# A change to a kernel

A Trainium2 kernel in Tile for eight cores. Each change is traced through the code before it is run; then its result is given, and at the end why.

## The inputs

From the reference program:

~~~python
kernel_name = 'mk_seq_postln_d1_jaxref_r2_29f903'
_drawn_inputs = setup_float32
def setup_float32(seed: int=0):
    np.random.seed(seed)
    _w = jnp.asarray
    def _L0_attn_setup():
        import jax, jax.numpy as jnp
        import numpy as np
        B, S, D = (8, 2048, 512)
        H, DK, DV, L = (8, 64, 64, 128)
        key = jax.random.key(0)
        ks = jax.random.split(key, 6)
        x = jax.random.normal(ks[0], (B, S, D), dtype=jnp.float32)
        sd = 1.0 / np.sqrt(D)
        Wq = jax.random.normal(ks[1], (D, H * DK), dtype=jnp.float32) * sd
        Wk = jax.random.normal(ks[2], (D, H * DK), dtype=jnp.float32) * sd
        Wv = jax.random.normal(ks[3], (D, H * DV), dtype=jnp.float32) * sd
        betas = jax.random.normal(ks[4], (1, H, 1, DV), dtype=jnp.float32)
        Wo = jax.random.normal(ks[5], (H * DV, D), dtype=jnp.float32) * (1.0 / np.sqrt(H * DV))
        return {'x': x, 'Wq': Wq, 'Wk': Wk, 'Wv': Wv, 'betas': betas, 'Wo': Wo}
    _L0_attn_in = _L0_attn_setup()
    def _L0_ffn_setup():
        import jax, jax.numpy as jnp
        import numpy as np
        EPS = 1e-05
        def _quantize(W):
            gamma = jnp.mean(jnp.abs(W))
            return jnp.clip(jnp.round(W / (gamma + EPS)), -1.0, 1.0)
        key = jax.random.key(0)
        k_x, k_w1, k_b1, k_w2, k_b2 = jax.random.split(key, 5)
        n_embd = 512
        d_ff = 4 * n_embd
        B, S = (4, 2048)
        bound1 = 1.0 / np.sqrt(n_embd)
        bound2 = 1.0 / np.sqrt(d_ff)
        x = jax.random.normal(k_x, (B, S, n_embd), dtype=jnp.float32)
        W1 = jax.random.uniform(k_w1, (d_ff, n_embd), jnp.float32, -bound1, bound1)
        b1 = jax.random.uniform(k_b1, (d_ff,), jnp.float32, -bound1, bound1)
        W2 = jax.random.uniform(k_w2, (n_embd, d_ff), jnp.float32, -bound2, bound2)
        b2 = jax.random.uniform(k_b2, (n_embd,), jnp.float32, -bound2, bound2)
        return {'x': x, 'W1': W1, 'b1': b1, 'W2': W2, 'b2': b2}
    _L0_ffn_in = _L0_ffn_setup()
    _d = {'L0_attn_x': _L0_attn_in['x'], 'L0_attn_Wq': _L0_attn_in['Wq'], 'L0_attn_Wk': _L0_attn_in['Wk'], 'L0_attn_Wv': _L0_attn_in['Wv'], 'L0_attn_betas': _L0_attn_in['betas'], 'L0_attn_Wo': _L0_attn_in['Wo'], 'L0_ffn_W1': _L0_ffn_in['W1'], 'L0_ffn_b1': _L0_ffn_in['b1'], 'L0_ffn_W2': _L0_ffn_in['W2'], 'L0_ffn_b2': _L0_ffn_in['b2']}
    _x0 = _d['L0_attn_x']
    _d['L0_attn_x'] = jax.random.normal(jax.random.fold_in(jax.random.key(0), 1), (8, 1024, 512), dtype=_x0.dtype)
    del _x0
    return _d
def setup_float32(seed=0):
    import zlib
    import numpy as np
    out = dict(_drawn_inputs(seed))
    spreads = {}
    factors = {'L0_ffn_b1': 43.484, 'L0_ffn_b2': 64.0}
    for name, (base, spread) in spreads.items():
        noise = np.random.default_rng([zlib.crc32(name.encode()), seed]).standard_normal(out[name].shape)
        drawn = base * np.exp(spread * noise) if base else spread * noise
        out[name] = jnp.asarray(drawn.astype(out[name].dtype))
    for name, factor in factors.items():
        out[name] = (out[name] * factor).astype(out[name].dtype)
    return out
def setup_inputs():
    return {k: jnp.asarray(v).astype(jnp.bfloat16) for k, v in setup_float32(0).items()}
~~~

## The kernel

This version passes the check below.

~~~python
from concourse import bass, mybir
from concourse.masks import make_identity
from concourse.libnrt import PhysicalAddress, logical_to_physical_core_id
from concourse.replica_groups import get_dma_mask_from_physical
BF = mybir.dt.bfloat16
F32 = mybir.dt.float32
ALU = mybir.AluOpType
ACT = mybir.ActivationFunctionType
AX = mybir.AxisListType
ENG = mybir.EngineType
GROUPS = [list(range(8))]
MESH = ("core_a", "core_b", "hbm")
EPS = 1e-5
def input_shard_spec():
    return {
        "L0_attn_x": (MESH, None, None),
        "L0_ffn_W1": (MESH, None),
        "L0_ffn_W2": (None, MESH),
    }
def kernel(tc, ins, outs):
    nc = tc.nc
    x, out = ins["L0_attn_x"], outs[0]
    W1, W2 = ins["L0_ffn_W1"], ins["L0_ffn_W2"]
    b1, b2, betas = ins["L0_ffn_b1"], ins["L0_ffn_b2"], ins["L0_attn_betas"]
    NCH, D, NH = 8, 512, 8
    from contextlib import ExitStack
    with ExitStack() as es:
        const = es.enter_context(tc.sbuf_pool(name="const", bufs=1))
        work = es.enter_context(tc.sbuf_pool(name="work", bufs=2))
        stat = es.enter_context(tc.sbuf_pool(name="stat", bufs=4))
        dram = es.enter_context(tc.tile_pool(name="dram", bufs=1, space=bass.MemoryType.DRAM))
        ps = es.enter_context(tc.psum_pool(name="ps", bufs=1))
        def mm_ps():
            return ps.tile([128, 512], F32, name="mm", bufs=5)
        def tr_ps():
            t = ps.tile([128, 4, 128], BF, name="tr", bufs=2)
            return t
        nc.scalar.preload_act_table_set("natural_log_exp_and_others")
        xn = const.tile([128, NCH, D], BF, name="xn")
        xr = x.rearrange("o (c p) d -> p (o c) d", p=128)
        w1s = const.tile([128, 2, 512], BF, name="w1s")
        w2s = const.tile([128, 4, 256], BF, name="w2s")
        wq = const.tile([128, 4, 512], BF, name="wq")
        wk = const.tile([128, 4, 512], BF, name="wk")
        wv = const.tile([128, 4, 512], BF, name="wv")
        wo = const.tile([128, 4, 512], BF, name="wo")
        for i in range(2):
            nc.sync.dma_start(out=xn[:, 2 * i:2 * i + 2, :], in_=xr[:, 2 * i:2 * i + 2, :])
        for w, nm in ((wk, "Wk"), (wq, "Wq")):
            for i in range(2):
                sl = slice(i * 256, i * 256 + 256)
                nc.sync.dma_start(out=w[:, :, sl], in_=ins["L0_attn_" + nm].rearrange("(k p) n -> p k n", p=128)[:, :, sl])
        gb = const.tile([128, 8, 64], BF, name="gb")
        gpb = const.tile([128, 4, 64], BF, name="gpb")
        b1n = const.tile([16, 128], BF, name="b1n")
        b2b = const.tile([128, 512], BF, name="b2b")
        bet = betas.rearrange("o h l d -> (o l) h d")
        bet2 = betas.rearrange("o (j q) l d -> (o l) q j d", q=2)
        nc.sync.dma_start(out=wv[:], in_=ins["L0_attn_Wv"].rearrange("(k p) n -> p k n", p=128))
        nc.sync.dma_start(out=w1s[:], in_=W1.rearrange("(t p) d -> p t d", p=128))
        nc.sync.dma_start(out=w2s[:], in_=W2.rearrange("(t p) f -> p t f", p=128))
        nc.sync.dma_start(out=gb[:], in_=bet.to_broadcast([128, 8, 64]))
        nc.sync.dma_start(out=gpb[0:64], in_=bet2[:, 0].to_broadcast([64, 4, 64]))
        nc.sync.dma_start(out=gpb[64:128], in_=bet2[:, 1].to_broadcast([64, 4, 64]))
        nc.sync.dma_start(out=xn[:, 4:8, :], in_=xr[:, 4:8, :])
        nc.sync.dma_start(out=wo[:], in_=ins["L0_attn_Wo"].rearrange("(k p) n -> p k n", p=128))
        nc.sync.dma_start(out=b1n[:], in_=b1.rearrange("(t p) -> t p", p=128))
        nc.sync.dma_start(out=b2b[:], in_=b2.rearrange("(o d) -> o d", o=1).to_broadcast([128, 512]))
        wz = const.tile([128, 512], BF, name="wz")
        nc.vector.memset(wz[:], 0.0)
        ident = const.tile([128, 128], BF, name="ident")
        make_identity(nc, ident[:])
        ones = const.tile([128, 128], F32, name="ones")
        nc.vector.memset(ones[:], 1.0)
        sel = const.tile([128, 4, 128], BF, name="sel")
        for q in range(2):
            r = slice(q * 64, q * 64 + 4)
            nc.vector.tensor_copy(out=sel[r], in_=ident[r, r].unsqueeze(2).to_broadcast([4, 4, 128]))
        mneg = [const.tile([128, 68], BF, name=f"mneg{i}") for i in range(2)]
        vb = [const.tile([128, 8, 65], BF, name=f"vb{i}") for i in range(3)]
        v2b = [const.tile([128, 8, 65], BF, name=f"v2b{i}") for i in range(3)]
        for t in mneg:
            nc.gpsimd.memset(t[:], 0.0)
        for t in vb + v2b:
            nc.gpsimd.memset(t[:, :, 64:65], 1.0)
        z0l = const.tile([1, 128], BF, name="z0l")
        nc.vector.memset(z0l[:], 1.0)
        z0r = const.tile([1, 4, 65], BF, name="z0r")
        nc.vector.memset(z0r[:], 0.0)
        nc.vector.memset(z0r[:, :, 64:65], 1.0 / 64)
        epst = const.tile([128, 1], F32, name="epst")
        nc.vector.memset(epst[:], EPS)
        gd = const.tile([128, 8, 64], BF, name="gd")
        gm = const.tile([128, 4, 65], F32, name="gm")
        nc.gpsimd.memset(gm[:], 1.0)
        def sigm(dst, b, sgn, name):
            n = list(b.shape)
            e = work.tile(n, F32, name=name, bufs=1)
            nc.vector.scalar_tensor_tensor(out=e[:], in0=b, scalar=-1.0, in1=b, op0=ALU.mult, op1=ALU.min)
            nc.scalar.activation(e[:], e[:], ACT.Exp)
            nc.scalar.activation(e[:], e[:], ACT.Ln, bias=1.0)
            m = work.tile(n, F32, name="r1")
            nc.vector.tensor_scalar(out=m[:], in0=b, scalar1=-sgn, scalar2=0.0, op0=ALU.mult, op1=ALU.max)
            nc.vector.tensor_tensor(out=e[:], in0=e[:], in1=m[:], op=ALU.add)
            nc.scalar.activation(dst, e[:], ACT.Exp, scale=-1.0)
        asum = const.tile([128, 2], F32, name="asum")
        asall = const.tile([128, 8, 2], F32, name="asall")
        wraw = const.tile([128, 2, 8, 128], BF, name="wraw")
        wqt = const.tile([128, 2, 1024], BF, name="wqt")
        wall = [const.tile([128, 8, 1024], BF, name=f"wall{i}") for i in range(2)]
        w1t = wall[0][:].rearrange("p r (c f) -> p r c f", c=4)
        w2t = wall[1][:].rearrange("p r (t d) -> p (r t) d", t=2)
        b1c = const.tile([128, 16], F32, name="b1c")
        def wprep_sums():
            nc.vector.tensor_reduce(out=asum[:, 0:1], in_=w1s[:], axis=AX.XY, op=ALU.add, apply_absolute_value=True)
            nc.vector.tensor_reduce(out=asum[:, 1:2], in_=w2s[:], axis=AX.XY, op=ALU.add, apply_absolute_value=True)
            with tc.collective(replica_groups=GROUPS, shared_outs=[asall[:]], sems=1) as cc:
                inc = cc.remote_dma_broadcast_einops(asall[:], asum[:], remote_sem=cc.sems[0], repeat="R p f -> S p R f")
                cc.wait_inc(cc.sems[0], inc, acquire=[asall[:]])
        def wprep_xpose(m, g):
            tp = tr_ps()
            for j in range(4):
                k = g * 4 + j
                if m == 0:
                    dc, ft = k // 2, k % 2
                    src = w1s[:, ft, dc * 128:(dc + 1) * 128]
                else:
                    ft, dc = k // 4, k % 4
                    src = w2s[:, dc, ft * 128:(ft + 1) * 128]
                nc.tensor.transpose(tp[:, j, :], src, ident[:])
            nc.scalar.copy(out=wraw[:, m, g * 4:g * 4 + 4, :], in_=tp[:])
        def wprep_quant():
            s2 = const.tile([128, 2], F32, name="s2")
            nc.vector.tensor_reduce(out=s2[:], in_=asall[:].rearrange("p r k -> p k r"), axis=AX.X, op=ALU.add)
            gps = mm_ps()
            nc.tensor.matmul(gps[:, 0:2], lhsT=ones[:], rhs=s2[:], start=True, stop=True)
            thr = const.tile([128, 2, 2], F32, name="thr")
            nc.vector.tensor_scalar(out=thr[:, 0, :], in0=gps[:, 0:2], scalar1=0.5 / (2048 * 512), scalar2=0.5 * EPS, op0=ALU.mult, op1=ALU.add)
            nc.vector.tensor_scalar(out=thr[:, 1, :], in0=thr[:, 0, :], scalar1=-1.0, scalar2=None, op0=ALU.mult)
            for m in range(2):
                src = wraw[:, m].rearrange("p a b -> p (a b)")
                ta = work.tile([128, 1024], BF, name="ta", bufs=1)
                nc.vector.tensor_scalar(out=ta[:], in0=src, scalar1=thr[:, 0, m:m + 1], scalar2=None, op0=ALU.is_gt)
                tb = work.tile([128, 1024], BF, name="tb", bufs=1)
                nc.vector.tensor_scalar(out=tb[:], in0=src, scalar1=thr[:, 1, m:m + 1], scalar2=None, op0=ALU.is_lt)
                nc.vector.tensor_tensor(out=wqt[:, m, :], in0=ta[:], in1=tb[:], op=ALU.subtract)
                with tc.collective(replica_groups=GROUPS, shared_outs=[wall[m][:]], sems=1) as cc:
                    inc = cc.remote_dma_broadcast_einops(wall[m][:], wqt[:, m, :], remote_sem=cc.sems[0], repeat="R p f -> S p R f")
                    cc.wait_inc(cc.sems[0], inc, acquire=[wall[m][:]])
            b1p = tr_ps()
            nc.tensor.transpose(b1p[:, 0, 0:16], b1n[:], ident[0:16, 0:16])
            nc.vector.tensor_copy(out=b1c[:], in_=b1p[:, 0, 0:16])
        xT = const.tile([128, 4, 1024], BF, name="xT")
        qT = [const.tile([128, 4, 512], BF, name=f"qT{i}") for i in range(2)]
        kT = [const.tile([128, 4, 512], BF, name=f"kT{i}") for i in range(2)]
        y = const.tile([128, NCH, 512], BF, name="y")
        yT = const.tile([128, 4, 1024], BF, name="yT")
        memp = ps.tile([128, 4, 65], F32, name="memp")
        def layernorm(pre, dst, on_act):
            st = stat.tile([128, 6], F32, name="bst")
            nc.vector.bn_stats(out=st[:], in_=pre)
            mv = stat.tile([128, 2], F32, name="bmv")
            nc.vector.bn_aggr(out=mv[:], in_=st[:])
            rs = stat.tile([128, 1], F32, name="brs")
            nc.scalar.activation(rs[:], mv[:, 1:2], ACT.Ln, bias=epst[:])
            nc.scalar.activation(rs[:], rs[:], ACT.Exp, scale=-0.5)
            if on_act:
                nm = stat.tile([128, 1], F32, name="bnm")
                nc.vector.tensor_scalar(out=nm[:], in0=mv[:, 0:1], scalar1=rs[:, 0:1], scalar2=-1.0, op0=ALU.mult, op1=ALU.mult)
                nc.scalar.activation(dst, pre, ACT.Identity, bias=nm[:], scale=rs[:])
            else:
                nc.vector.tensor_scalar(out=dst, in0=pre, scalar1=mv[:, 0:1], scalar2=rs[:, 0:1], op0=ALU.subtract, op1=ALU.mult)
        sqs, sks = [None] * 2, [None] * 2
        def xpose(c):
            tp = tr_ps()
            for k in range(4):
                nc.tensor.transpose(tp[:, k, :], xn[:, c, k * 128:(k + 1) * 128], ident[:])
            nc.scalar.copy(out=xT[:, :, c * 128:(c + 1) * 128], in_=tp[:])
        def project(half, which, pr):
            hs = slice(half * 512, half * 512 + 512)
            w, dst, sdst = (wk, kT[half], sks[half]) if which else (wq, qT[half], sqs[half])
            p = mm_ps()
            for k in range(4):
                nc.tensor.matmul(p[:], lhsT=w[:, k, pr * 128:(pr + 1) * 128], rhs=xT[:, k, hs], start=k == 0, stop=k == 3)
            nc.scalar.copy(out=dst[:, pr, :], in_=p[:])
            e = work.tile([128, 512], BF, name="elu")
            nc.vector.tensor_scalar(out=e[:], in0=dst[:, pr, :], scalar1=0.0, scalar2=None, op0=ALU.min)
            nc.scalar.activation(e[:], e[:], ACT.Exp)
            nc.vector.scalar_tensor_tensor(out=sdst[:, pr, :], in0=dst[:, pr, :], scalar=1.0, in1=e[:], op0=ALU.add, op1=ALU.max)
        mem_prev = [None]
        class Chunk:
            pass
        def at_scores(k):
            c, half, cs = k.c, k.c // 4, k.cs
            k.mn = mneg[c % 2]
            S = [mm_ps() for q in range(2)]
            for pr in range(4):
                for q in range(2):
                    r = slice(q * 64, q * 64 + 64)
                    nc.tensor.matmul(S[q][:, pr * 128:pr * 128 + 128], lhsT=qT[half][r, pr, cs], rhs=kT[half][r, pr, cs], start=True, stop=True)
            for q in range(2):
                nc.vector.tensor_reduce(out=k.mn[:, q * 64:q * 64 + 4], in_=S[q][:].rearrange("p (a b) -> p a b", a=4), axis=AX.X, op=ALU.max, negate=True)
        def at_values(k):
            c = k.c
            p = mm_ps()
            for j in range(4):
                nc.tensor.matmul(p[:], lhsT=xT[:, j, c * 128:c * 128 + 128], rhs=wv[:, j, :], start=j == 0, stop=j == 3)
            k.v, k.v2 = vb[c % 3], v2b[c % 3]
            nc.scalar.copy(out=k.v[:, :, 0:64], in_=p[:].rearrange("p (h d) -> p h d", h=8))
            nc.gpsimd.tensor_tensor(out=k.v2[:, :, 0:64], in0=k.v[:, :, 0:64], in1=gd[:], op=ALU.mult)
        def at_maxt(k):
            tp = tr_ps()
            nc.tensor.transpose(tp[0:68, 0, :], k.mn[:], ident[:])
            k.mT = work.tile([68, 128], BF, name="mT")
            nc.vector.tensor_copy(out=k.mT[:], in_=tp[0:68, 0, :])
        def at_skt(k):
            if k.c == NCH - 1:
                return
            skT = sks[k.c // 4]
            tp = tr_ps()
            for pr in range(4):
                nc.tensor.transpose(tp[:, pr, :], skT[:, pr, k.cs], ident[:])
            k.sk = work.tile([128, 512], BF, name="sk")
            nc.vector.tensor_copy(out=k.sk[:], in_=tp[:].rearrange("p a b -> p (a b)"))
        def at_probs(k):
            half, cs = k.c // 4, k.cs
            ST = [mm_ps() for q in range(2)]
            for pr in range(4):
                for q in range(2):
                    r = slice(q * 64, q * 64 + 64)
                    nc.tensor.matmul(ST[q][:, pr * 128:pr * 128 + 128], lhsT=kT[half][r, pr, cs], rhs=qT[half][r, pr, cs], start=pr == 0, stop=False, skip_group_check=True)
            for pr in range(4):
                for q in range(2):
                    r = slice(q * 64, q * 64 + 4)
                    nc.tensor.matmul(ST[q][:, pr * 128:pr * 128 + 128], lhsT=sel[r, pr, :], rhs=k.mT[r, :], start=False, stop=True, skip_group_check=True)
            k.PT = work.tile([128, 2, 512], BF, name="PT")
            for q in range(2):
                nc.scalar.activation(k.PT[:, q, :], ST[q][:], ACT.Exp, scale=0.125)
        def normed(dst, ps2, stname):
            for q in range(2):
                a3 = ps2[q][:, 0:260].rearrange("p (a b) -> p a b", b=65)
                ra = stat.tile([128, 4], F32, name=stname)
                nc.vector.reciprocal(out=ra[:], in_=a3[:, :, 64])
                nc.vector.tensor_tensor(out=dst[:, :, q, :], in0=a3[:, :, 0:64], in1=ra[:].unsqueeze(2).to_broadcast([128, 4, 64]), op=ALU.mult)
        def at_read(k):
            if k.c == 0:
                return
            mem = mem_prev[0]
            k.tA = work.tile([128, 4, 2, 64], BF, name="tA")
            A = [mm_ps() for q in range(2)]
            for pr in range(4):
                for q in range(2):
                    r = slice(q * 64, q * 64 + 64)
                    nc.tensor.matmul(A[q][:, pr * 65:pr * 65 + 65], lhsT=sqs[k.c // 4][r, pr, k.cs], rhs=mem[r, pr, :], start=True, stop=True)
            normed(k.tA, A, "ra")
        def at_write(k):
            if k.c == NCH - 1:
                return
            if k.c == 0:
                nc.tensor.matmul(memp[:].rearrange("p a b -> p (a b)"), lhsT=z0l[:], rhs=z0r[:].rearrange("p a b -> p (a b)"), start=True, stop=False, skip_group_check=True)
            for pr in range(4):
                for q in range(2):
                    h = 2 * pr + q
                    nc.tensor.matmul(memp[q * 64:q * 64 + 64, pr, :], lhsT=k.sk[:, h * 64:h * 64 + 64], rhs=k.v[:, h, :], start=False, stop=False, skip_group_check=True)
            mem = work.tile([128, 4, 65], BF, name="mem")
            nc.vector.tensor_tensor(out=mem[:], in0=memp[:], in1=gm[:], op=ALU.mult)
            mem_prev[0] = mem
        def at_local(k):
            B = [mm_ps() for q in range(2)]
            tB = work.tile([128, 4, 2, 64], BF, name="tB")
            for q in range(2):
                for pr in range(4):
                    nc.tensor.matmul(B[q][:, pr * 65:pr * 65 + 65], lhsT=k.PT[:, q, pr * 128:pr * 128 + 128], rhs=k.v2[:, 2 * pr + q, :], start=True, stop=True)
            normed(tB, B, "rb")
            k.att = tB
            if k.c > 0:
                k.att = work.tile([128, 4, 2, 64], BF, name="att")
                nc.vector.tensor_tensor(out=k.att[:], in0=k.tA[:], in1=tB[:], op=ALU.add)
        def at_attt(k):
            tp = tr_ps()
            for pr in range(4):
                nc.tensor.transpose(tp[:, pr, :], k.att[:, pr].rearrange("p q d -> p (q d)"), ident[:])
            k.aT = work.tile([128, 4, 128], BF, name="aT")
            nc.scalar.copy(out=k.aT[:], in_=tp[:])
        def at_out(k):
            p = mm_ps()
            nc.tensor.matmul(p[:], lhsT=ident[:], rhs=xn[:, k.c, :], start=True, stop=False)
            for pr in range(4):
                nc.tensor.matmul(p[:], lhsT=k.aT[:, pr, :], rhs=wo[:, pr, :], start=False, stop=pr == 3)
            layernorm(p[:], y[:, k.c, :], True)
        def at_yt(k):
            tp = tr_ps()
            for j in range(4):
                nc.tensor.transpose(tp[:, j, :], y[:, k.c, j * 128:(j + 1) * 128], ident[:])
            nc.scalar.copy(out=yT[:, :, k.c * 128:k.c * 128 + 128], in_=tp[:])
        FG = [(0, 2), (2, 6), (6, 8)]
        hts = {}
        def ffn1(g, ft):
            c0, c1 = FG[g]
            n = (c1 - c0) * 128
            if ft == 0:
                hts[g] = work.tile([128, 16, 512], BF, name="hT")
            hT = hts[g]
            p = mm_ps()
            for j in range(4):
                nc.tensor.matmul(p[:, 0:n], lhsT=w1t[:, ft // 2, j, (ft % 2) * 128:(ft % 2) * 128 + 128], rhs=yT[:, j, c0 * 128:c1 * 128], start=j == 0, stop=j == 3)
            if ft % 2 == 0:
                nc.scalar.activation(hT[:, ft, 0:n], p[:, 0:n], ACT.Relu, bias=b1c[:, ft:ft + 1])
            else:
                nc.vector.tensor_scalar(out=hT[:, ft, 0:n], in0=p[:, 0:n], scalar1=b1c[:, ft:ft + 1], scalar2=0.0, op0=ALU.add, op1=ALU.max)
        f2 = {}
        def ffn2(c, part):
            g = [i for i, (a, b) in enumerate(FG) if a <= c < b][0]
            cs = slice((c - FG[g][0]) * 128, (c - FG[g][0]) * 128 + 128)
            hT = hts[g]
            if part == 0:
                yb = work.tile([128, 512], BF, name="yb")
                nc.gpsimd.tensor_tensor(out=yb[:], in0=y[:, c, :], in1=b2b[:], op=ALU.add)
                f2[c] = mm_ps()
                f2[c, 1] = yb
            p = f2[c]
            for ft in range(part * 4, part * 4 + 4):
                nc.tensor.matmul(p[:], lhsT=hT[:, ft, cs], rhs=w2t[:, ft, :], start=ft == 0, stop=False)
            if part < 3:
                return
            nc.tensor.matmul(p[:], lhsT=ident[:], rhs=f2[c, 1][:], start=False, stop=True)
            o = work.tile([128, 512], BF, name="o", bufs=3)
            layernorm(p[:], o[:], False)
            send(c, o)
        recv = dram.tile([8, 7, 128, 512], BF, name="recv")
        outr = out.rearrange("b (c p) d -> c b p d", p=128)
        occ = [None]
        def send(c, o):
            cc = occ[0]
            for arm in tc.SwitchCoreId([ENG.Pool, ENG.SP], n=128):
                rank = arm.logical % 8
                root = logical_to_physical_core_id(arm.logical - rank, arm.node_id_4, trn_type="TRN2")
                if rank == 0:
                    nc.sync.dma_start(out=outr[c, 0], in_=o[:])
                    cc.wait_entry_barrier(synchronizes=[recv[c]])
                    total = 0
                    for s in range(1, 8):
                        sp = logical_to_physical_core_id(arm.logical + s, arm.node_id_4, trn_type="TRN2")
                        total += bin(get_dma_mask_from_physical(sp, root)).count("1")
                    cc.wait_inc(cc.sems[c], total, acquire=[recv[c]])
                    nc.sync.dma_start(out=outr[c, 1:8], in_=recv[c])
                else:
                    pa = PhysicalAddress.from_phys(root, node_id=arm.node_id_4)
                    cc.remote_dma(recv[c, rank - 1], o[:], remote_sem=cc.sems[c], pid=pa.pnc, routing_id=pa.rid,
                                  dma_engine_mask=get_dma_mask_from_physical(arm.pa.phys, root))
        for half in range(2):
            sqs[half] = work.tile([128, 4, 512], BF, name="sqT")
            sks[half] = work.tile([128, 4, 512], BF, name="skT")
        ev = []
        def at(t, fn, *a):
            ev.append((t, len(ev), fn, a))
        for c in range(NCH):
            k = Chunk()
            k.c, k.cs = c, slice((c % 4) * 128, (c % 4) * 128 + 128)
            for dt, fn in ((0, at_scores), (0.2, at_values), (2, at_maxt), (2.1, at_skt), (3, at_probs), (3.1, at_read), (3.2, at_write),
                           (5, at_local), (7, at_attt), (8.1, at_out), (10.5, at_yt)):
                at(4 * c + dt, fn, k)
        t = 0.3
        for m in range(2):
            for g in range(2):
                at(t, wprep_xpose, m, g)
                t += 0.01
        at(1.5, wprep_quant)
        for i, c in enumerate(range(4, 8)):
            at(0.5 + 0.5 * i, xpose, c)
        for i in range(8):
            at(2.5 + 1.6 * i, project, 1, 1 - i // 4, i % 4)
        f0 = [(ffn1, 0, ft) for ft in range(16)] + [(ffn2, c, p) for c in range(0, 2) for p in range(4)]
        t = 16.4
        for f in f0:
            at(t, *f)
            t += 0.5 if f[0] is ffn1 else 1.0
        f1 = [(ffn1, 1, ft) for ft in range(16)] + [(ffn2, c, p) for c in range(2, 6) for p in range(4)]
        t = 32.3
        for f in f1:
            at(t, *f)
            t += 0.5
        f1 = [(ffn1, 2, ft) for ft in range(16)] + [(ffn2, c, p) for c in range(6, 8) for p in range(4)]
        t = 60
        for f in f1:
            at(t, *f)
            t += 0.5
        ev.sort(key=lambda e: e[:2])
        with tc.manual_schedule(engines={ENG.PE, ENG.Activation, ENG.DVE}):
            warm = mm_ps()
            for i in range(12):
                nc.tensor.matmul(warm[:], lhsT=wz[:, 0:128], rhs=wz[:], start=True, stop=True)
            for c in range(4):
                xpose(c)
            for pr in range(4):
                project(0, 1, pr)
            for pr in range(4):
                project(0, 0, pr)
        with tc.manual_schedule(engines={ENG.PE}):
            sigm(gd[:], gb[:], -1.0, "ta")
            sigm(gm[:, :, 0:64], gpb[:], 1.0, "tb")
            wprep_sums()
            for e in [e for e in ev if e[0] < 16]:
                e[2](*e[3])
            with tc.collective(replica_groups=GROUPS, shared_outs=[recv[:]], sems=8) as cc:
                occ[0] = cc
                for e in [e for e in ev if e[0] >= 16]:
                    e[2](*e[3])
~~~

## The check

Each version is built for the chip and then run in the instruction-level simulator with its race detector on. The run must end, and the outputs must be finite and agree with the reference within bounds. A version can fail by a data race, a semaphore race, a deadlock, NaN or inf, wrong values, a read of memory that it has not written, or a refusal by the build. The simulator fills memory that was never written with NaN and refuses most reads of bytes that still belong to an earlier tile. Tile gives a tile its slot at its first write; tiles of one tag take their slots in the order in which the code first writes them, while other ready work may be reordered; a deadlock over slots is found when the kernel is built.

## Change 1, to the kernel above

~~~diff
--- before.py
+++ after.py
@@ -31,9 +31,9 @@
         dram = es.enter_context(tc.tile_pool(name="dram", bufs=1, space=bass.MemoryType.DRAM))
         ps = es.enter_context(tc.psum_pool(name="ps", bufs=1))
         def mm_ps():
-            return ps.tile([128, 512], F32, name="mm", bufs=5)
+            return ps.tile([128, 512], F32, name="mm", bufs=7)
         def tr_ps():
-            t = ps.tile([128, 4, 128], BF, name="tr", bufs=2)
+            t = ps.tile([128, 8, 128], BF, name="mm", bufs=7)
             return t
         nc.scalar.preload_act_table_set("natural_log_exp_and_others")
         xn = const.tile([128, NCH, D], BF, name="xn")
@@ -128,7 +128,7 @@
                     ft, dc = k // 4, k % 4
                     src = w2s[:, dc, ft * 128:(ft + 1) * 128]
                 nc.tensor.transpose(tp[:, j, :], src, ident[:])
-            nc.scalar.copy(out=wraw[:, m, g * 4:g * 4 + 4, :], in_=tp[:])
+            nc.scalar.copy(out=wraw[:, m, g * 4:g * 4 + 4, :], in_=tp[:, 0:4, :])
         def wprep_quant():
             s2 = const.tile([128, 2], F32, name="s2")
             nc.vector.tensor_reduce(out=s2[:], in_=asall[:].rearrange("p r k -> p k r"), axis=AX.X, op=ALU.add)
@@ -175,14 +175,18 @@
             tp = tr_ps()
             for k in range(4):
                 nc.tensor.transpose(tp[:, k, :], xn[:, c, k * 128:(k + 1) * 128], ident[:])
-            nc.scalar.copy(out=xT[:, :, c * 128:(c + 1) * 128], in_=tp[:])
-        def project(half, which, pr):
+            nc.scalar.copy(out=xT[:, :, c * 128:(c + 1) * 128], in_=tp[:, 0:4, :])
+        def project(half, which, pr, elu=True):
             hs = slice(half * 512, half * 512 + 512)
-            w, dst, sdst = (wk, kT[half], sks[half]) if which else (wq, qT[half], sqs[half])
+            w, dst = (wk, kT[half]) if which else (wq, qT[half])
             p = mm_ps()
             for k in range(4):
                 nc.tensor.matmul(p[:], lhsT=w[:, k, pr * 128:(pr + 1) * 128], rhs=xT[:, k, hs], start=k == 0, stop=k == 3)
             nc.scalar.copy(out=dst[:, pr, :], in_=p[:])
+            if elu:
+                project_elu(half, which, pr)
+        def project_elu(half, which, pr):
+            dst, sdst = (kT[half], sks[half]) if which else (qT[half], sqs[half])
             e = work.tile([128, 512], BF, name="elu")
             nc.vector.tensor_scalar(out=e[:], in0=dst[:, pr, :], scalar1=0.0, scalar2=None, op0=ALU.min)
             nc.scalar.activation(e[:], e[:], ACT.Exp)
@@ -221,7 +225,7 @@
             for pr in range(4):
                 nc.tensor.transpose(tp[:, pr, :], skT[:, pr, k.cs], ident[:])
             k.sk = work.tile([128, 512], BF, name="sk")
-            nc.vector.tensor_copy(out=k.sk[:], in_=tp[:].rearrange("p a b -> p (a b)"))
+            nc.vector.tensor_copy(out=k.sk[:], in_=tp[:, 0:4, :].rearrange("p a b -> p (a b)"))
         def at_probs(k):
             half, cs = k.c // 4, k.cs
             ST = [mm_ps() for q in range(2)]
@@ -281,7 +285,7 @@
             for pr in range(4):
                 nc.tensor.transpose(tp[:, pr, :], k.att[:, pr].rearrange("p q d -> p (q d)"), ident[:])
             k.aT = work.tile([128, 4, 128], BF, name="aT")
-            nc.scalar.copy(out=k.aT[:], in_=tp[:])
+            nc.scalar.copy(out=k.aT[:], in_=tp[:, 0:4, :])
         def at_out(k):
             p = mm_ps()
             nc.tensor.matmul(p[:], lhsT=ident[:], rhs=xn[:, k.c, :], start=True, stop=False)
@@ -292,7 +296,7 @@
             tp = tr_ps()
             for j in range(4):
                 nc.tensor.transpose(tp[:, j, :], y[:, k.c, j * 128:(j + 1) * 128], ident[:])
-            nc.scalar.copy(out=yT[:, :, k.c * 128:k.c * 128 + 128], in_=tp[:])
+            nc.scalar.copy(out=yT[:, :, k.c * 128:k.c * 128 + 128], in_=tp[:, 0:4, :])
         FG = [(0, 2), (2, 6), (6, 8)]
         hts = {}
         def ffn1(g, ft):
@@ -357,26 +361,28 @@
         for c in range(NCH):
             k = Chunk()
             k.c, k.cs = c, slice((c % 4) * 128, (c % 4) * 128 + 128)
-            for dt, fn in ((0, at_scores), (0.2, at_values), (2, at_maxt), (2.1, at_skt), (3, at_probs), (3.1, at_read), (3.2, at_write),
-                           (5, at_local), (7, at_attt), (8.1, at_out), (10.5, at_yt)):
+            for dt, fn in ((0, at_scores), (0.2, at_values), (1.3, at_skt), (2, at_maxt), (3, at_probs), (3.1, at_read), (3.2, at_write),
+                           (5.2, at_local), (8, at_attt), (9.3, at_out), (12.2, at_yt)):
                 at(4 * c + dt, fn, k)
-        t = 0.3
-        for m in range(2):
-            for g in range(2):
-                at(t, wprep_xpose, m, g)
-                t += 0.01
-        at(1.5, wprep_quant)
+        at(0.1, sigm, gd[:], gb[:], -1.0, "ta")
+        at(0.15, sigm, gm[:, :, 0:64], gpb[:], 1.0, "tb")
+        for pr in range(4):
+            at(0.4, project_elu, 0, 0, pr)
+        at(1.4, wprep_sums)
         for i, c in enumerate(range(4, 8)):
-            at(0.5 + 0.5 * i, xpose, c)
+            at(1.5 + i, xpose, c)
+        for i in range(4):
+            at(3.6 + i, wprep_xpose, i // 2, i % 2)
+        at(8.5, wprep_quant)
         for i in range(8):
-            at(2.5 + 1.6 * i, project, 1, 1 - i // 4, i % 4)
+            at(5.6 + 1.3 * i, project, 1, 1 - i // 4, i % 4)
         f0 = [(ffn1, 0, ft) for ft in range(16)] + [(ffn2, c, p) for c in range(0, 2) for p in range(4)]
-        t = 16.4
+        t = 16.6
         for f in f0:
             at(t, *f)
             t += 0.5 if f[0] is ffn1 else 1.0
         f1 = [(ffn1, 1, ft) for ft in range(16)] + [(ffn2, c, p) for c in range(2, 6) for p in range(4)]
-        t = 32.3
+        t = 32.6
         for f in f1:
             at(t, *f)
             t += 0.5
@@ -393,13 +399,11 @@
             for c in range(4):
                 xpose(c)
             for pr in range(4):
-                project(0, 1, pr)
-            for pr in range(4):
-                project(0, 0, pr)
+                project(0, 1, pr, False)
+            for pr in range(4):
+                project(0, 0, pr, False)
+                project_elu(0, 1, pr)
         with tc.manual_schedule(engines={ENG.PE}):
-            sigm(gd[:], gb[:], -1.0, "ta")
-            sigm(gm[:, :, 0:64], gpb[:], 1.0, "tb")
-            wprep_sums()
             for e in [e for e in ev if e[0] < 16]:
                 e[2](*e[3])
             with tc.collective(replica_groups=GROUPS, shared_outs=[recv[:]], sems=8) as cc:
~~~

### Trace

1. Hunks in order.
   - `mm_ps`/`tr_ps`: tag "mm" goes from 5 to 7 slots. The "tr" tag disappears; transpose tiles become `[128, 8, 128]` BF under "mm".
   - `wprep_xpose`, `xpose`, `at_skt`, `at_attt`, `at_yt`: the evacuation reads `tp[:, 0:4, :]`.
   - `project` is split: `project_elu` holds the elu part, with flag `elu=True`.
   - Event times: `at_skt` 2.1→1.3, `at_local` 5→5.2, `at_attt` 7→8, `at_out` 8.1→9.3, `at_yt` 10.5→12.2.
   - `sigm` twice, `project_elu(0, 0, pr)` and `wprep_sums` become events; times of `xpose`, `wprep_xpose`, `wprep_quant`, second-half `project` and the FFN groups move.
   - First scheduled block: `project` runs without elu; `project_elu(0, 1, pr)` is interleaved. Three calls leave the head of the second block.

2. PSUM space. "mm" as F32 is 512 × 4 = 2048 bytes; the transpose tile is 8 × 128 × 2 = 2048 bytes. Both fill one bank. 7 banks plus `memp` (4 × 65 × 4 = 1040 bytes, padded to one bank) is 8 of 8. The other PSUM users all go through the two helpers, so the space closes exactly. Mixed dtypes in one tag already occur with "ta" (F32 in `sigm`, BF in `wprep_quant`), and a tag is sized to its largest tile.

3. Is any unwritten half of the larger transpose tile read? Four transposes write `tp[:, 0..3, :]`. Readers: `wraw` copy, `xT` copy, `sk` copy, `aT` copy and `yT` copy all read `0:4`. `at_maxt` reads `tp[0:68, 0, :]`, written by the transpose of `[128, 68]`. `b1c` reads `b1p[:, 0, 0:16]`, written from `[16, 128]`. Every remaining `tp` read lies inside what was written. The `sk` rearrange gives 4 × 128 = 512, matching `[128, 512]`.

4. Does sharing banks between transposes and accumulations disturb the written-bits? `at_probs` uses `start=pr == 0` and then `start=False` for other columns of each bank. The Trainium skill's PSUM page says a `first_mm` matmul clears bits over the whole 2 KiB bank and the quadrants written. With 128 output partitions, pr=0 clears all four quadrants, so pr=1..3 overwrite and the `sel` matmuls add. A bank's transpose history therefore does not matter. `ffn1`, `ffn2`, `project`, `at_values` and `at_out` start a full 512- or n-column group. `at_scores`, `at_read` and `at_local` start every column block. `memp` keeps its own bank, so its long-open group is never cleared by the new sharing.

5. PE writes from different row tiles into one bank. In `at_scores`, `at_probs` and `at_read`, q=0 uses partitions 0–63 and q=1 uses 64–127, with separate tiles `S[q]`, `ST[q]`, `A[q]`. Two live tiles have different banks. A reused bank has normally been emptied by ACT or DVE first, so the release waits for that reader. `warm` has no reader, but its matmuls use all 128 rows and the following transposes do too. This closes.

6. Can the merged tag deadlock? PE order is the code order in both blocks. The tile held longest is `f2[c]`, from part 0 to part 3. For c=0 the parts are at 16.6 + 8 = 24.6, 25.6, 26.6 and 27.6. Between them come `at_local` for c=5 at 25.2 (two tiles), `at_skt` at 25.3, `at_maxt` at 26, `at_probs` at 27 (two) and `at_read` at 27.1 (two), among others. Under a strict rotation the eighth allocation would need the held bank. The language's slots come from a free pool, so one stays held and six circulate. The largest simultaneous demand within an event is two. Every other tile but `warm`, which has no reader, has its evacuation inside its own event or call, depending only on earlier PE work. No wait on a later PE instruction appears.

7. First block, manual on PE, ACT and DVE. For pr=0: ACT copies `qT[0]` pr 0, then `project_elu(0, 1, 0)` does DVE min over `kT[0][:, 0, :]`, ACT Exp, DVE max into `sks[0]`. `kT[0]` was copied by the four preceding `project(0, 1, pr, False)` calls. "elu" has 2 slots; each is written by DVE, transformed by ACT and read by DVE before the next but one. The in-order queues hold no cycle. The last trip, pr=3, completes `sks[0]`.

8. Names and timing of the moved elu. `sqs`/`sks` are filled with tiles by the `for half` loop before `ev` is run. `project_elu(0, 0, pr)` at 0.4 writes `sqs[0]`; the first read is `at_read` of c=1 at 7.1. `at_skt` of c=0 at 1.3 reads `sks[0]`, complete from step 7. Half 1: `xpose` 4..7 at 1.5, 2.5, 3.5, 4.5; `project` at 5.6, 6.9, … 14.7 with elu defaulted. `at_scores` of c=4 comes at 16 and `at_skt` at 17.3. All data exist, under the same names.

9. Moved `sigm`. gd at 0.1 precedes `at_values` of c=0 at 0.2, which reads `gd[:]`. gm at 0.15 precedes `at_write` of c=0 at 3.2; column 64 comes from the memset to 1. "ta" and "tb" have one slot each, first written by `sigm`, then by `wprep_quant` at 8.5, in code order, with all readers of the first inside `sigm`. This closes.

10. Weight preparation. `wprep_sums` at 1.4 precedes `wprep_quant` at 8.5, which reads `asall` after the `wait_inc`. `wprep_xpose` at 3.6, 4.6, 5.6, 6.6 gives (m, g) = (0,0), (0,1), (1,0), (1,1): all of `wraw` before 8.5. Collective order on every core remains sums, wall 0, wall 1, recv; none is nested. `wall` and `b1c` are first used by `ffn1` at 16.6. The collective lines and semaphore counts themselves are untouched.

11. Rotating buffers with the longer pipeline.
   - `vb`/`v2b`, 3 deep: written 4c+0.2, last read 4c+5.2, rewritten 4c+12.2.
   - `sk`: written 4c+1.3, read 4c+3.2, next 4c+5.3.
   - `PT` and `tA`: from about 4c+3 to 4c+5.2, 2 slots; the third writer is 4c+11.
   - `tB`/`att`: written 4c+5.2, read 4c+8, next 4c+9.2. `aT`: 4c+8 to 4c+9.3, next 4c+12.
   - `mneg[c % 2]`: written 4c, read 4c+2, rewritten 4c+8.
   - `mem`: `at_read` at 4c+3.1 precedes `at_write` at 4c+3.2, so it takes the previous chunk's memory, as intended.

12. Does the FFN start too early? Group 0 needs `yT` of c=0,1: 12.2 and 16.2, before 16.6. Group 1 needs c=2..5: c=5 is at 32.2, before 32.6. Group 2 needs c=7 at 40.2, before 60. "hT", 2 slots: group 0 ends at 24.6 + 7 = 31.6, group 1 at 48.1, so group 2 finds group 0's slot free. `send` occurs only from `ffn2`, beyond 16, where `occ[0]` is set.

13. Weighing. No fault was found. The riskiest change is the single seven-slot PSUM tag with a long-held `f2[c]`, closed by free-pool slots and evacuations inside each event. Next is the `yT` margin of 0.4 before each early FFN group, closed by the times in step 12. The forecast is a pass, with a remaining doubt about scheduler behaviour at the full eight banks.

Verdict before the run: it passes the check (chance of passing: 90 in 100).

### Result

The version passed the check.

## Why change 1 passed

A near version read memory that it had not written, or went out of bounds:

~~~text
concourse.bass_interp.WorkerFailure: Worker process crashed during simulation: 2 (exit code 1), 7 (exit code 1)
Worker 2 raised RuntimeError: Attempt to read data for sbuf tensor gd_171 (id: 32) accessed memory that's uninitialized
(The other workers' errors are in this exception's `raised`, and on stderr.)
~~~

From that version to this one:

~~~diff
--- before.py
+++ after.py
@@ -365,6 +365,6 @@
                            (5.2, at_local), (8, at_attt), (9.3, at_out), (12.2, at_yt)):
                 at(4 * c + dt, fn, k)
-        at(0.25, sigm, gd[:], gb[:], -1.0, "ta")
-        at(0.3, sigm, gm[:, :, 0:64], gpb[:], 1.0, "tb")
+        at(0.1, sigm, gd[:], gb[:], -1.0, "ta")
+        at(0.15, sigm, gm[:, :, 0:64], gpb[:], 1.0, "tb")
         for pr in range(4):
             at(0.4, project_elu, 0, 0, pr)
~~~

The riskiest move turned two `sigm` calls, formerly traced at the head of the second block, into entries of `ev`, so their place depends on a sort key. `at_values` of chunk 0 sits at 4·0 + 0.2 = 0.2 and reads `gd[:]` in `nc.gpsimd.tensor_tensor(out=k.v2[:, :, 0:64], in0=k.v[:, :, 0:64], in1=gd[:], op=ALU.mult)`. `gd` has one writer: the last activation in `sigm`, with `dst` as `gd[:]`.

Tile draws a dependency from the accesses in the order they are traced. `ev.sort(key=lambda e: e[:2])` sets that order. With `at(0.1, sigm, gd[:], gb[:], -1.0, "ta")` the write is traced before the read, and the Pool multiply waits for it.

The near version had 0.25, after 0.2. There the first multiply was traced with no earlier write of `gd` to wait on, and the simulator refused the read: "sbuf tensor gd_171 (id: 32) accessed memory that's uninitialized". The message names the tensor, not the reader; the multiply is its only reader in the printed code.

The second line, 0.3 to 0.15, was not needed for this: `gm` columns 0:64 are first read in `at_write` at 3.2, after either time. The rule comes from the code and the message.

On a chip. No chip run of this version is shown, and a pass in the simulator leaves that open.

The trace in hindsight. The forecast was right. Step 9 decided it: "gd at 0.1 precedes `at_values` of c=0 at 0.2", exactly the order that the near version broke. The final weighing instead called the PSUM tag the riskiest change; the near run shows the margin of 0.1 around `gd` was the sharp one. Recounted: 7 banks plus `memp` make 8; `yT` of chunk 1 comes at 16.2 and of chunk 5 at 32.2, before 16.6 and 32.6; second-half `project` runs from 5.6 to 14.7. Step 1 is loose in one place: it says that the FFN groups move, but the third group keeps `t = 60`. The free-pool reading in step 6 rested on the described slot behaviour; the pass shows this build found no deadlock.

To carry over. When setup calls become entries of a time-sorted event list, compare each call's sort key with the key of the first event that reads its output, since Tile orders a read only after a write traced before it.
